# A change to a kernel

A Trainium2 kernel in raw Bass. Each change is traced through the code before it is run; then its result is given, and at the end why.

## The inputs

From the reference program:

~~~python
kernel_name = 'mk_adj_ffn_d2_adj_r2_1b211c'
~~~

The reference program's inputs, by name, type and shape:

~~~text
x: float32 [32, 256, 256]
adj: int32 [32, 256, 256]
L0_gnn_Wq: float32 [256, 256]
L0_gnn_bq: float32 [256]
L0_gnn_Wk: float32 [256, 256]
L0_gnn_bk: float32 [256]
L0_gnn_Wv: float32 [256, 256]
L0_gnn_bv: float32 [256]
L0_gnn_Wo: float32 [256, 256]
L0_gnn_bo: float32 [256]
L0_ffn_W_f: float32 [512, 256]
L0_ffn_b_f: float32 [256]
L0_ffn_W_i: float32 [512, 256]
L0_ffn_b_i: float32 [256]
L0_ffn_W_c: float32 [512, 256]
L0_ffn_b_c: float32 [256]
L0_ffn_W_o: float32 [512, 256]
L0_ffn_b_o: float32 [256]
L1_gnn_attn_w: float32 [3, 512]
L1_gnn_attn_b: float32 [3]
L1_gnn_W1: float32 [3, 256, 1024]
L1_gnn_b1: float32 [3, 1024]
L1_gnn_W2: float32 [3, 1024, 256]
L1_gnn_b2: float32 [3, 256]
L1_gnn_g1: float32 [3, 256]
L1_gnn_beta1: float32 [3, 256]
L1_gnn_g2: float32 [3, 256]
L1_gnn_beta2: float32 [3, 256]
L1_ffn_weight: float32 [256, 256]
~~~

## The kernel

This version passes the check below. Parts that the changes do not touch are left out, as marked.

~~~python
from contextlib import ExitStack
import numpy as np
import concourse.bass as bass
from concourse import mybir
F32 = mybir.dt.float32
F32R = mybir.dt.float32r
BF16 = mybir.dt.bfloat16
I32 = mybir.dt.int32
ALU = mybir.AluOpType
ACT = mybir.ActivationFunctionType
AX = mybir.AxisListType
P = 128
B, N, D = 32, 256, 256
NT = N // P
KC = D // P
H, HD = 8, 32
HG = P // HD
L = 3
FF = 4 * D
MC = FF // P
# ... lines 21 to 24 left out
HQ = D // Q
SEG = 2
# ... lines 27 to 30 left out
def after(eng, sem, value):
    if isinstance(value, int) and value <= 0:
        return
    eng.wait_ge(sem, value)
# ... lines 35 to 37 left out
def constants(nc, t):
    with ExitStack() as ctx:
        cleared, made, picks_cleared = (t.keep.enter_context(nc.semaphore(n)) for n in ("cleared", "made", "picks_cleared"))
        t.spent_sems += [cleared, made, picks_cleared]
        with nc.Block() as block:
# ... lines 43 to 55 left out
            def _(dve):
# ... lines 57 to 59 left out
                for k in BIAS_AT:
                    dve.tensor_copy(t.pick[k:k + Q, :].rearrange("k (j b) -> k j b", j=Q),
                                    t.ident[k:k + Q, k:k + Q].unsqueeze(2).broadcast_to((Q, Q, B)))
def attention_phase(nc, t, a, masks_out):
    with ExitStack() as ctx:
        def sb(name, shape, dt=F32):
            return ctx.enter_context(nc.sbuf_tensor("a_" + name, shape, dt))
# ... lines 67 to 71 left out
        wo = sb("wo", [P, KC, D])
        w_upper, w_rest = ([sb(f"w{n}_{part}", [P, KC, D], F32R) for n in "qkv"] for part in ("upper", "rest"))
        bq_col, bk_col, bqs_col, qscale = (sb(n, [P, w]) for n, w in (("bq", KC), ("bk", KC), ("bqs", KC), ("qscale", 1)))
        bv_row, bo_row = sb("bv_row", [P, D]), sb("bo_row", [P, D])
# ... lines 76 to 78 left out
        xn, xn2 = sb("xn", [P, NT, D]), sb("xn2", [P, NT, D])
        xnT_upper, xnT_rest = (sb(n, [P, KC, N], F32R) for n in ("xnT_upper", "xnT_rest"))
        qT, kT = (sb(n, [P, KC, N]) for n in ("qT", "kT"))
        v = sb("v", [P, NT, D])
        probs = [sb(f"probs{i}", [P, NT, N]) for i in range(PROBS)]
        probsT = [sb(f"probsT{i}", [P, NT, N]) for i in range(H)]
        wq, wk, wv = probsT[0:3]
# ... lines 86 to 122 left out
        def exists(b):
            return not isinstance(b, int) or 0 <= b < B
        with nc.Block() as block:
# ... lines 126 to 161 left out
            def _(pool):
# ... lines 163 to 179 left out
                def norm2(b):
                    pool.wait_ge(heads_ps, b + 2 if not isinstance(b, int) or b < B - 1 else B)
# ... lines 182 to 186 left out
                def spread_out(b):
                    pool.wait_ge(tiny_done, b + 1)
                    after(pool, heads_ps, b)
                    pool.tensor_tensor(spread[:, :, :, :],
                                       tiny_rden[:, :, :].rearrange("p h t -> p t h").unsqueeze(3).broadcast_to((P, NT, H, HD)),
                                       t.ones.unsqueeze(2).unsqueeze(3).broadcast_to((P, NT, H, HD)),
# ... lines 193 to 259 left out
            def _(act):
# ... lines 261 to 270 left out
                def late_out(b, h):
                    act.wait_ge(turned_ps, b * H + h + 1)
                    after(act, heads_ps, b)
                    act.activation(probsT[h][:, :, :], turn_bank[h % 2][:, :], ACT.Copy).then_inc(late_done, 1)
# ... lines 275 to 278 left out
                def xn2T_out(b):
                    act.wait_ge(xn2T_ps, b + 1)
                    bank = in_bank if isinstance(b, int) and b == B - 2 else head_bank
# ... lines 282 to 310 left out
            def _(dve):
# ... lines 312 to 337 left out
                def v_out(b):
                    dve.wait_ge(v_ps, b + 1)
                    dve.tensor_tensor(v[:, :, :], in_bank[:, :].rearrange("p (t d) -> p t d", t=NT),
                                      bv_row[:, :].unsqueeze(1).broadcast_to((P, NT, D)), ALU.add).then_inc(v_done, 1)
# ... lines 342 to 345 left out
                def early_out(b, h):
                    dve.wait_ge(turned_ps, b * H + h + 1)
                    after(dve, heads_ps, b)
                    dve.tensor_copy(probsT[h][:, :, :], turn_bank[h % 2][:, :]).then_inc(early_done, 1)
# ... lines 350 to 357 left out
                def gate(b):
                    dve.wait_ge(proj_ps, b + 1)
                    after(dve, xn2T_ps, b)
                    dve.tensor_tensor(gated[:, :, :], head_bank[:, :].rearrange("p (t d) -> p t d", t=NT),
                                      bo_row[:, :].unsqueeze(1).broadcast_to((P, NT, D)), ALU.add).then_inc(gated_done, 1)
# ... lines 363 to 438 left out
            def _(pe):
# ... lines 440 to 449 left out
                def turn_xn2(b):
                    pe.wait_ge(xn2_done, b + 1)
                    if isinstance(b, int) and b == B - 2:
# ... lines 453 to 455 left out
                    if isinstance(b, int) and b == B - 1:
# ... lines 457 to 460 left out
                def multiply(out, w, x, first, last):
                    (w_up, w_low), (x_up, x_low) = w, x
                    pe.matmul(out, w_up, x_up, start=first, stop=False)
# ... lines 464 to 481 left out
                def values(b):
                    if exists(b - 1):
                        pe.wait_ge(rden_done, b)
                    for it in range(NT):
                        for c in range(KC):
                            last = multiply(in_bank[:, it * D:(it + 1) * D],
# ... lines 488 to 514 left out
                def weigh(b):
# ... lines 516 to 519 left out
                    for g in range(KC):
                        for kt in range(NT):
                            for j in range(HG):
                                h = g * HG + j
                                pe.matmul(head_bank[j * HD:(j + 1) * HD, g * N:(g + 1) * N], v[:, kt, h * HD:(h + 1) * HD],
                                          probsT[h][:, kt, :], start=(kt == 0), stop=(kt == NT - 1), tile_position=(0, j * HD))
                    pe.wait_ge(spread_done, b + 1)
                    pe.wait_ge(k_done, (min(b + 2, B) if isinstance(b, int) else b + 2) * KC)
# ... lines 528 to 532 left out
                def project(b):
                    pe.wait_ge(heads_done, b + 1)
                    after(pe, xn2T_done, b if not isinstance(b, int) or b < B - 1 else B - 2)
                    for it in range(NT):
                        for c in range(KC):
                            last = pe.matmul(head_bank[:, it * D:(it + 1) * D], outT[:, c, it * P:(it + 1) * P],
# ... lines 539 to 578 left out
def load_lstm_weights(eng, t, a):
    for g, name in enumerate(("i", "c", "f", "o")):
        w, b = a[f"L0_ffn_W_{name}"], a[f"L0_ffn_b_{name}"]
        eng.dma_start(t.wx[:, :, g, :], w[0:D, :].rearrange("(c p) n -> p c n", p=P)).then_inc(t.lstm_weights_in, 16)
        rows = w[D:2 * D, :].rearrange("(j c d) n -> j d c n", j=Q, c=KC)
# ... lines 584 to 588 left out
def lstm_phase(nc, t, a, hidden):
    with ExitStack() as ctx:
        def sb(name, shape, dt=F32):
            return ctx.enter_context(nc.sbuf_tensor("l_" + name, shape, dt))
# ... lines 593 to 598 left out
        ic, f, to, og = sb("ic", [P, 2, HQ]), sb("f", [P, HQ]), sb("to", [P, HQ]), sb("og", [P, HQ])
# ... lines 600 to 608 left out
        STEPS = 2 * SEG
        with nc.Block() as block:
            @block.sync
            def _(sp):
                for spent in t.spent_sems:
                    sp.sem_clear(spent)
                with sp.Fori(0, N // STEPS) as s:
                    for half in range(2):
                        sp.wait_ge(h_done, s * STEPS + (half + 1) * SEG)
                        for j in range(Q):
                            sp.dma_start(hidden[:, bass.ds(s * STEPS + half * SEG, SEG), j * HQ:(j + 1) * HQ],
                                         hs[half][j * B:(j + 1) * B, :, :]).then_inc(stored[half], 16)
                for half in range(2):
                    sp.wait_ge(stored[half], N // STEPS * Q * 16)
# ... lines 623 to 629 left out
            def _(pe):
                def step(n, u):
                    parts = ((ic_bank[u % 2], slice(0, 2), ic_ps), (f_bank[u % 2], slice(2, 3), f_ps),
                             (o_bank[u % 2], slice(3, 4), o_ps))
# ... lines 634 to 673 left out
            def _(dve):
                def step(s, u):
                    n, half = s * STEPS + u, u // SEG
# ... lines 677 to 688 left out
                    if u % SEG == 0:
                        dve.wait_ge(stored[half], s * Q * 16)
                    dve.tensor_tensor(hs[half][:, u % SEG, :], og[:, :], tanh_c[:, :], ALU.mult).then_inc(h_done, 1)
                    dve.wait_ge(h_done, n + 1)
                    dve.transpose(hT[:, :, :], hs[half][:, u % SEG, :]).then_inc(hT_done, 1)
                dve.memset(cell[:, :], 0.0).then_inc(cell_done, 1)
                dve.memset(hT[:, :, :], 0.0).then_inc(hT_done, 1)
                with dve.Fori(0, N // STEPS) as s:
                    for u in range(STEPS):
                        step(s, u)
def gnn_phase(nc, t, a, hidden, masks, aside):
    with ExitStack() as ctx:
        def sb(name, shape, dt=F32):
            return ctx.enter_context(nc.sbuf_tensor("g_" + name, shape, dt))
        def ps(name):
            return ctx.enter_context(nc.psum_tensor("g_" + name, [P, 512], F32))
        def sem(name):
# ... lines 706 to 712 stand in the diff
            part = small[:, at:at + n]
            return part if len(shape) == 1 else part.rearrange("p (t w) -> p t w", w=shape[1])
        w1_upper, w1_rest = sb("w1_upper", [P, KC, FF], F32R), sb("w1_rest", [P, KC, FF], F32R)
        hT_upper, hT_rest = sb("hT_upper", [P, KC, N], F32R), sb("hT_rest", [P, KC, N], F32R)
        w2_at = nc.sbuf_base
        w2_rest, w2_upper = sb("w2_rest", [P, MC, D], F32R), sb("w2_upper", [P, MC, D], F32R)
        w2_raw = over("w2_raw", [P, MC, D], w2_at)
        aw = t.aw
        g1_row, beta1_row, b2_row, g2_row, beta2_row = (
            sb(n, [P, D]) for n in ("g1_row", "beta1_row", "b2_row", "g2_row", "beta2_row"))
        g1_col, beta1_col, b1_col, b1_shifted, ab_cols = tiny(KC), tiny(KC), tiny(MC), tiny(MC), tiny(L)
        warm = tiny(NT)
        parts = sb("parts", [P, 2, NT], F32R)
        upper, lower = parts[:, 0, :], parts[:, 1, :]
        knee, top, shift = tiny(NT), tiny(NT), tiny(NT)
        slopes = sb("slopes", [P, NT, N])
# ... lines 729 to 739 stand in the diff
            return kept.rearrange("p m d -> p (m d)").rearrange("p (c f) -> p c f", c=KC)
        stats1, mv1, veps1, minus1, rstd1, nb1 = (tiny(NT, w) for w in (6, 2, 1, 1, 1, 1))
        stats3, mv3, veps3, minus3, rstd3, nb3 = (tiny(NT, w) for w in (6, 2, 1, 1, 1, 1))
        stats2, mv2, veps2, minus2, rstd2, nb2 = (tiny(NT, w) for w in (6, 2, 1, 1, 1, 1))
        score_bank, turn_bank, agg_bank, ff_bank = ps("S"), ps("T"), ps("A"), ps("F")
        hidden_bank = [ps(f"H{q}") for q in range(MC // 2)]
        NB = MC // 2
        rows_in, cols_in, net_in, finish_in = sem("rows_in"), sem("cols_in"), sem("net_in"), sem("finish_in")
        ROWS_IN, COLS_IN, FINISH_IN = 3 * 16, 3 * 16, 2 * 16
        w1_in, aw_in, aw_first_in, hs_in, gmask_in = (sem(n) for n in ("w1_in", "aw_in", "aw_first_in", "hs_in", "gmask_in"))
        hs_first = [sem(f"hs_first{e}") for e in range(4)]
        extra_x, extra_stats, extra_mv, extra_veps, extra_rstd, extra_nb, extra_nodes, extra_done = (
            sem("extra_" + n) for n in ("x", "stats", "mv", "veps", "rstd", "nb", "nodes", "done"))
        (parts_done, scores_ps, slopes_done, top_done, shift_done, exp_done, rtotal_done, turned_ps, turned_done, agg_ps,
         pair_done, nodes_done) = (sem(n) for n in (
            "parts_done", "scores_ps", "slopes_done", "top_done", "shift_done", "exp_done", "rtotal_done", "turned_ps",
            "turned_done", "agg_ps", "pair_done", "nodes_done"))
        r1_done, stats1_done, mv1_done, veps1_done, rstd1_done, nb1_done, norm1_done = (
            sem(n) for n in ("r1_done", "stats1_done", "mv1_done", "veps1_done", "rstd1_done", "nb1_done", "norm1_done"))
        r2_done, stats2_done, mv2_done, veps2_done, rstd2_done, nb2_done, norm2_done, scaled_done = (
            sem(n) for n in ("r2_done", "stats2_done", "mv2_done", "veps2_done", "rstd2_done", "nb2_done", "norm2_done",
                             "scaled_done"))
        hg_done, h_done, hT_ps, hT_upper_done, hT_done, hidden_ps, gelu_done, ff_ps = (
            sem(n) for n in ("hg_done", "h_done", "hT_ps", "hT_upper_done", "hT_done", "hidden_ps", "gelu_done", "ff_ps"))
        w1_upper_done, w1_done, bias_ps, bias_done, ident_done = (
            sem(n) for n in ("w1_upper_done", "w1_done", "bias_ps", "bias_done", "ident_done"))
        sums_done, warm_done = sem("sums_done"), sem("warm_done")
        aside_out, aside_in = sem("aside_out"), sem("aside_in")
# ... lines 768 to 774 stand in the diff
            return len(ON_ACT[l])
# ... lines 776 to 784 stand in the diff
                earlier = lambda b: (l, b) if b >= 0 else ((l - 1, B + b) if l > 0 else None)
                beyond = lambda b: (l, b) if b < B else ((l + 1, b - B) if l < L - 1 else None)
                for b in range(3):
                    body((l, b + 3), (l, b + 2), (l, b + 1), (l, b), earlier(b - 1), earlier(b - 2))
                with eng.Fori(3, B - 4) as b:
                    body((l, b + 3), (l, b + 2), (l, b + 1), (l, b), (l, b - 1), (l, b - 2))
                for b in range(B - 4, B):
                    body(beyond(b + 3), beyond(b + 2), beyond(b + 1), (l, b), (l, b - 1), (l, b - 2))
            end((L - 1, B - 2), (L - 1, B - 1))
        def entering(now):
            l, b = now
            return b + 4 if l == 0 and (not isinstance(b, int) or b + 4 < B) else None
        def leaving(past):
            return past[1] if past and past[0] == L - 1 else None
        passed, pool_passed = sem("passed"), sem("pool_passed")
        with nc.Block() as block:
            @block.sync
            def _(sp):
                def load_hidden(e, done):
                    sp.dma_start(t.nodes[:, e, :, :], hidden[e].rearrange("(t p) d -> p t d", p=P)).then_inc(done, 16)
# ... lines 805 to 807 left out
                sp.dma_start(aw_first[:, :, :], a["L1_gnn_attn_w"][0].rearrange("(s d) -> s d", s=2).partition_broadcast(P)
                             ).then_inc(aw_first_in, 16)
                sp.dma_start(ab_cols[:, :], a["L1_gnn_attn_b"].partition_broadcast(P)).then_inc(aw_first_in, 16)
                for l in range(L):
# ... lines 812 to 833 left out
                    sp.dma_start(w2_raw[:, 0:MC // 2, :], w2_src[:, 0:MC // 2, :]).then_inc(w2_half_in, 16)
                    after(sp, ff_ps, l * B)
                    sp.dma_start(w2_raw[:, MC // 2:MC, :], w2_src[:, MC // 2:MC, :]).then_inc(net_in, 16)
# ... lines 837 to 839 left out
                    if l < L - 1:
                        after(sp, pair_done, 2 * l * B)
# ... lines 842 to 848 left out
                sp.wait_ge(pair_done, 2 * (L - 1) * B)
                sp.dma_start(t.aw[:, :, :], a["L1_ffn_weight"].rearrange("(c p) n -> p c n", p=P)).then_inc(t.ffn_weight_in, 16)
                sp.wait_ge(w1_done, 2 * L)
                sp.wait_ge(bias_done, L)
                sp.dma_start(lent, aside[:, :, :, :]).then_inc(aside_in, 16)
            @block.gpsimd
            def _(pool):
# ... lines 856 to 870 left out
                def residual(l, b):
                    n = l * B + b
                    if isinstance(b, int) and b == 0:
# ... lines 874 to 887 left out
                def scale(l, b):
# ... lines 889 to 891 left out
                    for it in range(NT):
                        last = pool.tensor_tensor(t.nodes[:, b, it, :], r2[:, it, :], g2_row[:, :], ALU.mult)
                    last.then_inc(scaled_done, 1)
                def move(l, b):
                    n = l * B + b
                    alone(pool, scaled_done, n + 1, pool_passed)
                    for it in range(NT):
                        last = pool.tensor_tensor(t.nodes[:, b, it, :], t.nodes[:, b, it, :], beta2_row[:, :], ALU.add)
                    last.then_inc(nodes_done, 1)
                def enter(e):
                    if isinstance(e, int) and e < 4:
# ... lines 903 to 905 left out
                    pool.tensor_tensor(t.x[:, e, :, :], t.x[:, e, :, :], t.nodes[:, e, :, :], ALU.add).then_inc(extra_x, 1)
                def leave(b):
                    pool.wait_ge(nodes_done, (L - 1) * B + b + 1)
                    if isinstance(b, int) and b >= B - LENT:
                        pool.wait_ge(aside_in, 16)
                    pool.tensor_tensor(t.x[:, b, :, :], t.x[:, b, :, :], t.nodes[:, b, :, :], ALU.add).then_inc(extra_x, 1)
                def start(later, soon, at):
                    for e in range(3):
                        enter(e)
                        rsqrt_extra(e)
                    enter(3)
                    rsqrt1(*at)
                    rsqrt_extra(3)
# ... lines 919 to 930 stand in the diff
                    if behind:
                        scale(*behind)
                        move(*behind)
                    if e is not None:
                        rsqrt_extra(e)
                    if gone is not None:
                        rsqrt_extra(B + gone)
                def end(past, at):
                    leave(past[1])
                    rsqrt2(*at)
                    rsqrt_extra(B + past[1])
                    scale(*at)
                    move(*at)
                    leave(at[1])
# ... lines 945 to 947 left out
            def _(act):
# ... lines 949 to 969 left out
                def feed(l, b, part):
                    n = l * B + b
                    if part[0] == 0:
                        if isinstance(b, int) and b == 0:
# ... lines 974 to 977 left out
                    for q in part:
                        act.wait_ge(hidden_ps, n * NB + q + 1)
                        for i in range(2):
                            last = act.activation(act_raw[:, 2 * q + i, :], hidden_bank[q][:, i * N:(i + 1) * N], ACT.Gelu,
                                                  bias=b1_shifted[:, 2 * q + i:2 * q + i + 1])
                        last.then_inc(gelu_done, 1)
                        if q in ON_ACT[l]:
                            act.wait_ge(gelu_done, n * NB + q + 1)
                            act.activation(act_upper[:, 2 * q:2 * q + 2, :], act_raw[:, 2 * q:2 * q + 2, :],
# ... lines 987 to 1001 left out
                def norm_extra(n, g):
                    act.wait_ge(extra_nb, n + 1)
                    for it in range(NT):
                        last = act.activation(t.nodes[:, g, it, :], t.x[:, g, it, :], ACT.Identity, bias=nb3[:, it, :],
                                              scale=rstd3[:, it, :])
                    last.then_inc(extra_nodes, 1)
                def w1_uppers(l, half):
                    act.wait_ge(w1_in, (l + 1) * 16)
                    act.wait_ge(cols_in, (l + 1) * COLS_IN)
                    after(act, hidden_ps, l * B * NB)
                    part = slice(half * FF // 2, (half + 1) * FF // 2)
                    for c in range(KC):
                        last = act.activation(w1_upper[:, c, part], w1_of(l)[:, c, part], ACT.Copy, scale=g1_col[:, c:c + 1])
# ... lines 1015 to 1021 stand in the diff
                    act.wait_ge(hT_ps, n + 1)
                    after(act, hidden_ps, n * NB)
                    act.activation(hT_upper[:, :, :], agg_bank[:, :], ACT.Copy).then_inc(hT_upper_done, 1)
                def start(later, soon, at):
                    act.dma_start(t.gmask[:, :], masks[0]).then_inc(gmask_in, 16)
                    norm_extra(0, 0)
                    slope(*at)
                    warm_up(*at)
                    attend(*at)
                    load_mask(*at)
                    norm_extra(1, 1)
# ... lines 1033 to 1042 left out
                def body(later, soon, ahead, now, behind, past):
                    gone = leaving(past)
                    crossing = ahead and now[0] < ahead[0]
# ... lines 1046 to 1048 left out
                    feed(*now, range(0, 2))
# ... lines 1050 to 1053 left out
                    if gone is not None and not (isinstance(gone, int) and gone == 0):
                        norm_extra(B + gone - 1, gone - 1)
                    if isinstance(now[1], int) and now[1] == 0:
                        w2_uppers(now[0], 1)
                    early = now[0] == 0 and not crossing
                    feed(*now, range(2, 3))
                    if early:
                        norm1(*ahead)
                    feed(*now, range(3, NB))
                    if crossing:
                        w1_uppers(ahead[0], 0)
                    if early:
                        hT_out(*ahead)
                    if ahead and not early:
                        norm1(*ahead)
                    if soon:
                        warm_up(*soon)
                    if ahead and not early:
                        hT_out(*ahead)
                    if crossing:
                        w1_uppers(ahead[0], 1)
                    if soon:
                        attend(*soon)
                    if crossing:
                        w2_uppers(ahead[0], 0)
                def end(past, at):
# ... lines 1080 to 1083 left out
                    act.wait_ge(gmask_in, (L * B + 1) * 16)
                walk(act, start, body, end)
            @block.vector
            def _(dve):
                def as_neighbour(l, b):
                    n = l * B + b
                    pair = t.pair[:, b, :, :]
                    if l == 0:
                        dve.wait_ge(extra_done, b + 1)
                    else:
                        dve.wait_ge(pair_done, 2 * (n - B + 1))
# ... lines 1095 to 1102 left out
                    for it in range(NT):
                        last = dve.tensor_tensor_reduce(out=slopes[:, it, :], in0=score_bank[:, it * N:(it + 1) * N],
                                                        in1=slopes[:, it, :], scale=1.0, scalar=-3.0e38, op0=ALU.add,
                                                        op1=ALU.max, accum_out=top[:, it:it + 1])
                    last.then_inc(top_done, 1)
                    dve.wait_ge(top_done, n + 1)
                    dve.tensor_scalar(shift[:, :], top[:, :], -1.0, None, ALU.mult).then_inc(shift_done, 1)
                def reciprocals(l, b):
                    n = l * B + b
                    dve.wait_ge(exp_done, n + 1)
                    dve.reciprocal(rtotal[:, :], total[:, :]).then_inc(rtotal_done, 1)
                def turned(l, b):
                    n = l * B + b
                    dve.wait_ge(turned_ps, n + 1)
                    after(dve, agg_ps, n)
                    dve.tensor_copy(probsT[:, :, :], turn_bank[:, :]).then_inc(turned_done, 1)
                def aggregated(l, b):
                    n = l * B + b
                    dve.wait_ge(agg_ps, n + 1)
                    dve.wait_ge(rtotal_done, n + 1)
                    after(dve, hT_ps, n)
                    after(dve, hg_done, n)
                    for it in range(NT):
                        last = dve.scalar_tensor_tensor(out=r1[:, it, :], in0=agg_bank[:, it * D:(it + 1) * D],
                                                        scalar=rtotal[:, it:it + 1], in1=t.nodes[:, b, it, :],
                                                        op0=ALU.mult, op1=ALU.add)
                    last.then_inc(r1_done, 1)
                    alone(dve, r1_done, n + 1, passed)
                    for it in range(NT):
                        last = dve.bn_stats(stats1[:, it, :], r1[:, it, :])
                    last.then_inc(stats1_done, 1)
                    alone(dve, stats1_done, n + 1, passed)
                    for it in range(NT):
                        last = dve.bn_aggr(mv1[:, it, :], stats1[:, it, :])
                    last.then_inc(mv1_done, 1)
                def split_hT(l, b):
                    n = l * B + b
                    dve.wait_ge(hT_upper_done, n + 1)
                    dve.tensor_tensor(hT_rest[:, :, :], agg_bank[:, :].rearrange("p (c n) -> p c n", c=KC),
                                      hT_upper[:, :, :].bitcast(F32), ALU.subtract).then_inc(hT_done, 1)
                def split_w1(l, half):
                    dve.wait_ge(w1_upper_done, 2 * l + half + 1)
                    part = slice(half * FF // 2, (half + 1) * FF // 2)
                    for c in range(KC):
                        last = dve.scalar_tensor_tensor(out=w1_rest[:, c, part], in0=w1_of(l)[:, c, part],
                                                        scalar=g1_col[:, c:c + 1], in1=w1_upper[:, c, part].bitcast(F32),
                                                        op0=ALU.mult, op1=ALU.subtract)
# ... lines 1150 to 1156 stand in the diff
                    n = l * B + b
                    for q in part:
                        span = slice(2 * q, 2 * q + 2)
                        on_act = sum(k < q for k in ON_ACT[l])
                        if q in ON_ACT[l]:
                            dve.wait_ge(upper_by_act, before(l, act_uppers) + b * act_uppers(l) + on_act + 1)
# ... lines 1163 to 1169 stand in the diff
                    dve.wait_ge(bias_ps, l + 1)
                    after(dve, gelu_done, l * B * NB)
                    dve.tensor_tensor(b1_shifted[:, :], turn_bank[:, 0:MC], b1_col[:, :], ALU.add).then_inc(bias_done, 1)
                def feed(l, b):
                    n = l * B + b
                    dve.wait_ge(ff_ps, n + 1)
                    dve.wait_ge(h_done, n + 1)
                    after(dve, scaled_done, n)
                    dve.tensor_tensor(r2[:, :, :], ff_bank[:, :].rearrange("p (t d) -> p t d", t=NT), h[:, :, :],
                                      ALU.add).then_inc(r2_done, 1)
                def stats2_of(l, b):
                    n = l * B + b
                    alone(dve, r2_done, n + 1, passed)
                    for it in range(NT):
                        last = dve.bn_stats(stats2[:, it, :], r2[:, it, :])
                    last.then_inc(stats2_done, 1)
                def moments2(l, b):
                    n = l * B + b
                    alone(dve, stats2_done, n + 1, passed)
                    for it in range(NT):
                        last = dve.bn_aggr(mv2[:, it, :], stats2[:, it, :])
# ... lines 1191 to 1197 stand in the diff
                def next_pair(l, b, s):
                    n = l * B + b
                    dve.wait_ge(nodes_done, n + 1)
                    dve.wait_ge(aw_in, (l + 1) * 16)
                    dve.wait_ge(parts_done, 2 * n + 2)
                    pairs(b, aw, s).then_inc(pair_done, 1)
                def pair_entered(e, s):
                    dve.wait_ge(extra_nodes, e + 1)
                    last = pairs(e, aw_first, s)
                    if s == 1:
                        last.then_inc(extra_done, 1)
                def moments_extra(n, g):
# ... lines 1210 to 1217 left out
                def most_left(n, g):
                    dve.wait_ge(extra_nodes, n + 1)
                    dve.tensor_reduce(t.mosts[:, bass.ds(g, 1)], t.nodes[:, g, :, :], AX.XY, ALU.max,
                                      apply_absolute_value=True).then_inc(extra_done, 1)
                def start(later, soon, at):
                    dve.tensor_copy(t.ident_r[:, :], t.ident[:, :]).then_inc(ident_done, 1)
                    moments_extra(0, 0)
                    dve.wait_ge(aw_first_in, 2 * 16)
                    pair_entered(0, 0)
                    pair_entered(0, 1)
                    as_neighbour(*at)
                    moments_extra(1, 1)
                    largest(*at)
                    reciprocals(*at)
                    moments_extra(2, 2)
                    turned(*at)
                    pair_entered(1, 0)
                    pair_entered(1, 1)
                    as_neighbour(*soon)
                    split_w1(0, 0)
                    aggregated(*at)
                    pair_entered(2, 0)
                    pair_entered(2, 1)
                    largest(*soon)
                    as_neighbour(*later)
                    split_w1(0, 1)
                    shift_bias(0)
                    split_hT(*at)
                    moments_extra(3, 3)
                    split_w2(0, 0)
                def body(later, soon, ahead, now, behind, past):
                    l, b = now
                    e, gone = entering(now), leaving(past)
                    crossing = ahead and l < ahead[0]
                    first = isinstance(b, int) and b == 0
                    pairing = past and gone is None
                    if behind:
                        feed(*behind)
                        stats2_of(*behind)
                    if ahead:
# ... lines 1258 to 1265 stand in the diff
                        reciprocals(*ahead)
                        aggregated(*ahead)
                    split_act(l, b, range(1, 2))
                    entered = later and later[0] == 0
                    if entered:
                        pair_entered(later[1], 0)
                        pair_entered(later[1], 1)
                        as_neighbour(*later)
                    if first:
                        split_w2(l, 1)
                    split_act(l, b, range(2, 3))
                    if later and not entered:
                        as_neighbour(*later)
                    split_act(l, b, range(3, NB))
                    if crossing:
                        split_w1(ahead[0], 0)
                    if e is not None:
                        moments_extra(e, e)
                    if gone is not None:
                        if not (isinstance(gone, int) and gone == 0):
                            most_left(B + gone - 1, gone - 1)
                        moments_extra(B + gone, gone)
                    if pairing and not crossing and not entered:
                        next_pair(*past, 0)
                    if ahead:
                        split_hT(*ahead)
                    if crossing:
                        split_w1(ahead[0], 1)
                        shift_bias(ahead[0])
# ... lines 1295 to 1299 left out
                    if crossing:
                        split_w2(ahead[0], 0)
# ... lines 1302 to 1312 left out
            def _(pe):
                def scores(l, b):
# ... lines 1315 to 1320 left out
                    for k in range(2):
                        for jt in range(NT):
                            last = pe.matmul(score_bank[:, :].rearrange("p (t s j) -> p t s j", t=NT, s=NT)[:, :, jt, :],
                                             parts[:, k, jt:jt + 1].broadcast_to((P, P)),
                                             t.ident_r[:, :].unsqueeze(1).broadcast_to((P, NT, P)), start=False, stop=True,
                                             skip_group_check=True)
                    last.then_inc(scores_ps, 1)
                def turn_probs(l, b):
                    n = l * B + b
                    pe.wait_ge(exp_done, n + 1)
                    if isinstance(b, int) and b == 1:
# ... lines 1332 to 1337 left out
                def aggregate(l, b):
# ... lines 1339 to 1341 left out
                    for it in range(NT):
                        for jt in range(NT):
                            last = pe.matmul(agg_bank[:, it * D:(it + 1) * D], probsT[:, jt, it * P:(it + 1) * P],
                                             t.nodes[:, b, jt, :], start=(jt == 0), stop=(jt == NT - 1))
# ... lines 1346 to 1354 left out
                def shift_bias(l):
# ... lines 1356 to 1358 left out
                    for m in range(MC):
# ... lines 1360 to 1363 left out
                def up(l, b, chunks):
                    n = l * B + b
                    if chunks[0] == 0:
                        pe.wait_ge(hT_done, n + 1)
                        after(pe, gelu_done, n * NB)
                    if isinstance(b, int) and b == 0 and chunks[0] % (MC // 2) == 0:
                        pe.wait_ge(w1_done, 2 * l + chunks[0] // (MC // 2) + 1)
                    for m in chunks:
                        for c in range(KC):
                            for k, (w, x) in enumerate(((w1_upper, hT_upper), (w1_upper, hT_rest), (w1_rest, hT_upper))):
                                last = pe.matmul(hidden_bank[m // 2][:, m % 2 * N:(m % 2 + 1) * N],
                                                 w[:, c, m * P:(m + 1) * P], x[:, c, :], start=(c == 0 and k == 0),
                                                 stop=(c == KC - 1 and k == 2))
                        if m % 2 == 1:
                            last.then_inc(hidden_ps, 1)
                def down(l, b, chunks):
                    n = l * B + b
                    if chunks[0] == 0:
# ... lines 1382 to 1400 stand in the diff
                                                 start=(m == 0 and it == 0 and k == 0),
                                                 stop=(m == MC - 1 and k == len(products) - 1), skip_group_check=True)
                        if isinstance(b, int) and b == B - 1 and l < L - 1 and m == MC // 2 - 1:
                            last.then_inc(half_ps, 1)
                        if m == MC - 1:
                            last.then_inc(ff_ps, 1)
                def start(later, soon, at):
                    pe.wait_ge(ident_done, 1)
                    scores(*at)
                    turn_probs(*at)
                    aggregate(*at)
                    scores(*soon)
# ... lines 1413 to 1419 stand in the diff
                    if ahead:
                        turn_probs(*ahead)
# ... lines 1422 to 1432 stand in the diff
                    if ahead and now[0] < ahead[0]:
                        shift_bias(ahead[0])
                walk(pe, start, body, lambda past, at: None)
def last_phase(nc, t, a, out):
    STEP = float(2 ** 20)
    LEAST = 1.5 * 2 ** 14
    EXPONENT, HALF = 0x7F800000, 0x00400000
    U32, U16 = mybir.dt.uint32, mybir.dt.uint16
    with ExitStack() as ctx:
        def sb(name, shape, dt=F32):
            return ctx.enter_context(nc.sbuf_tensor("q_" + name, shape, dt))
# ... lines 1444 to 1446 left out
        wstep, wsum = (sb(n, [P, KC, D]) for n in ("wstep", "wsum"))
        wq = sb("wq", [P, KC, D], BF16)
# ... lines 1449 to 1451 left out
        val, total = ([sb(f"{n}{i}", [P, NT, D]) for i in range(2)] for n in ("val", "total"))
        power_of, step_of = ([sb(f"{n}{i}", [P, NT, D], BF16) for i in range(2)] for n in ("power", "step"))
        xqT = [sb(f"xqT{i}", [P, KC, N], BF16) for i in range(2)]
        product, res = ([sb(f"{n}{i}", [P, NT, D]) for i in range(2)] for n in ("product", "res"))
# ... lines 1456 to 1464 left out
        def staggered(eng, early, late):
            early(0, 0)
            with eng.Fori(0, G - 1) as g:
                early(g, 1)
                late(g, 0)
                early(g + 1, 0)
                late(g, 1)
            early(G - 1, 1)
            late(G - 1, 0)
            late(G - 1, 1)
        with nc.Block() as block:
# ... lines 1476 to 1484 left out
            def _(pool):
# ... lines 1486 to 1488 left out
                with pool.Fori(0, G) as g:
                    for i in range(2):
                        pool.wait_ge(product_done[i], g + 1)
                        pool.wait_ge(stored[i], g * 16)
                        pool.tensor_tensor(res[i][:, :, :], product[i][:, :, :], t.x[:, g * 2 + i, :, :], ALU.add).then_inc(res_done[i], 1)
            @block.scalar
            def _(act):
# ... lines 1496 to 1499 left out
                def rescale(g, i):
                    act.wait_ge(out_ps[i], g + 1)
                    act.wait_ge(res_done[i], g)
                    act.activation(product[i][:, :, :], out_bank[i][:, :].rearrange("p (t d) -> p t d", t=NT), ACT.Identity,
# ... lines 1504 to 1508 left out
            def _(pe):
# ... lines 1510 to 1519 left out
                def multiply(g, i):
                    pe.wait_ge(turned_done[i], g + 1)
                    pe.wait_ge(product_done[i], g)
                    for it in range(NT):
                        for c in range(KC):
                            last = pe.matmul(out_bank[i][:, it * D:(it + 1) * D], xqT[i][:, c, it * P:(it + 1) * P],
# ... lines 1526 to 1531 left out
            def _(dve):
                def quantise(g):
                    for i in range(2):
                        dve.wait_ge(sum_done[i], g)
                        dve.tensor_scalar(val[i][:, :, :], t.nodes[:, g * 2 + i, :, :], scale[:, 0:1], FP8_MAX, ALU.mult,
# ... lines 1537 to 1582 left out
def build_program(nc, a, out):
    hidden = nc.dram_tensor("hidden", (B, N, D), F32, kind="Internal").ap()
    masks = nc.dram_tensor("masks", (B, P, NT * N), BF16, kind="Internal").ap()
    aside = nc.dram_tensor("aside", (P, LENT, NT, D), F32, kind="Internal").ap()
    t = Shared()
    with ExitStack() as ctx:
        def sb(name, shape, dt=F32):
            return ctx.enter_context(nc.sbuf_tensor(name, shape, dt))
        t.x = sb("x", [P, B, NT, D])
        t.seq = sb("seq", [P, KC, N, B])
        t.nodes = t.seq[:, :, :, :].rearrange("p c n b -> p (c n b)").rearrange("p (g t d) -> p g t d", g=B, t=NT)
# ... lines 1594 to 1598 left out
        small = sb("eps_power", [P, 3, NT])
        t.eps, t.power, t.minus = small[:, 0, :], small[:, 1, :], small[:, 2, :]
        t.ident_r = sb("ident_r", [P, P], F32R)
        with ExitStack() as lstm:
# ... lines 1603 to 1608 left out
            t.wx, t.wh = (lstm.enter_context(nc.sbuf_tensor(n, [P, KC, GATES, D], F32)) for n in ("wx", "wh"))
# ... lines 1610 to 1612 left out
        t.aw = sb("aw", [P, 2, D])
# ... lines 1614 to 1620 left out
def kernel(**inputs):
# ... lines 1622 to 1631 left out
    out = nc.dram_tensor("out_0_dram", (B, N, D), F32, kind="ExternalOutput").ap()
# ... lines 1633 to 1635 left out
~~~

## The check

Each version is built for the chip and then run in the instruction-level simulator with its race detector on. The run must end, and the outputs must be finite and agree with the reference within bounds. A version can fail by a data race, a semaphore race, a deadlock, NaN or inf, wrong values, a read of memory that it has not written, or a refusal by the build. The simulator fills memory that was never written with NaN and refuses most reads of bytes that still belong to an earlier tile.

## Change 1, to the kernel above

~~~diff
--- before.py
+++ after.py
@@ -706,7 +706,7 @@
             return ctx.enter_context(nc.semaphore("g_" + name))
         def over(name, shape, at):
             return nc.alloc_sbuf_tensor_at("g_" + name, shape, F32, offset=at)
-        small, used = sb("small", [P, 112]), []
+        small, used = sb("small", [P, 116]), []
         def tiny(*shape):
             n, at = int(np.prod(shape)), sum(used)
             used.append(n)
@@ -729,11 +729,11 @@
         probs, probsT = sb("probs", [P, NT, N]), sb("probsT", [P, NT, N])
         total, rtotal = tiny(NT), tiny(NT)
         r1, h, r2 = (sb(n, [P, NT, D]) for n in ("r1", "h", "r2"))
-        product = [sb(f"product{s}", [P, NT, D]) for s in range(2)]
+        unread = tiny(2, NT)
+        aw_first = sb("aw_first", [P, NT, D])
         act_at = nc.sbuf_base
         act_rest, act_upper = sb("act_rest", [P, MC, N], F32R), sb("act_upper", [P, MC, N], F32R)
         act_raw = over("act_raw", [P, MC, N], act_at)
-        aw_first = over("aw_first", [P, NT, D], act_at + 4 * MC * N)
         lent = t.x[:, B - LENT:B, :, :]
         def w1_of(l):
             kept = act_raw[:, :, :] if l == 0 else lent.rearrange("p g t d -> p (g t) d")
@@ -768,7 +768,6 @@
         half_ps, w2_half_in, w2_upper_done, w2_done = (sem(n) for n in ("half_ps", "w2_half_in", "w2_upper_done", "w2_done"))
         upper_by_act, upper_by_dve, act_done = (sem(n) for n in ("upper_by_act", "upper_by_dve", "act_done"))
         ON_ACT = ((1, 2, 3), (1, 3), (3,))
-        FIRST = (1, 0, 0)
         def before(l, per_graph):
             return B * sum(per_graph(k) for k in range(l))
         def act_uppers(l):
@@ -776,9 +775,9 @@
         def dve_uppers(l):
             return banks(l) - len(ON_ACT[l])
         def banks(l):
-            return NB - FIRST[l]
-        def w2_part(l, half):
-            return slice(max(half * MC // 2, 2 * FIRST[l]), (half + 1) * MC // 2)
+            return NB
+        def w2_part(half):
+            return slice(half * MC // 2, (half + 1) * MC // 2)
         def walk(eng, start, body, end):
             start((0, 2), (0, 1), (0, 0))
             for l in range(L):
@@ -919,12 +918,12 @@
                 def body(later, soon, ahead, now, behind, past):
                     e, gone = entering(now), leaving(past)
                     residual(*now)
+                    if gone is not None:
+                        leave(gone)
                     if behind:
                         rsqrt2(*behind)
                     if e is not None:
                         enter(e)
-                    if gone is not None:
-                        leave(gone)
                     residual_end(*now)
                     if ahead:
                         rsqrt1(*ahead)
@@ -1015,7 +1014,7 @@
                     last.then_inc(w1_upper_done, 1)
                 def w2_uppers(l, half):
                     act.wait_ge((w2_half_in, net_in)[half], (l + 1) * 16)
-                    part = w2_part(l, half)
+                    part = w2_part(half)
                     act.activation(w2_upper[:, part, :], w2_raw[:, part, :], ACT.Copy).then_inc(w2_upper_done, 1)
                 def hT_out(l, b):
                     n = l * B + b
@@ -1150,7 +1149,7 @@
                     last.then_inc(w1_done, 1)
                 def split_w2(l, half):
                     dve.wait_ge(w2_upper_done, 2 * l + half + 1)
-                    part = w2_part(l, half)
+                    part = w2_part(half)
                     dve.tensor_tensor(w2_rest[:, part, :], w2_raw[:, part, :], w2_upper[:, part, :].bitcast(F32),
                                       ALU.subtract).then_inc(w2_done, 1)
                 def split_act(l, b, part):
@@ -1163,7 +1162,7 @@
                         else:
                             dve.wait_ge(gelu_done, n * NB + q + 1)
                             dve.tensor_copy(act_upper[:, span, :], act_raw[:, span, :]).then_inc(upper_by_dve, 1)
-                            dve.wait_ge(upper_by_dve, before(l, dve_uppers) + b * dve_uppers(l) + q - FIRST[l] - on_act + 1)
+                            dve.wait_ge(upper_by_dve, before(l, dve_uppers) + b * dve_uppers(l) + q - on_act + 1)
                         dve.tensor_tensor(act_rest[:, span, :], act_raw[:, span, :], act_upper[:, span, :].bitcast(F32),
                                           ALU.subtract).then_inc(act_done, 1)
                 def shift_bias(l):
@@ -1191,7 +1190,7 @@
                     last.then_inc(mv2_done, 1)
                 def pairs(b, weights, s):
                     for it in range(NT):
-                        last = dve.scalar_tensor_tensor(out=product[s][:, it, :], in0=t.nodes[:, b, it, :], scalar=1.0,
+                        last = dve.scalar_tensor_tensor(out=unread[:, s, it:it + 1].broadcast_to((P, D)), in0=t.nodes[:, b, it, :], scalar=1.0,
                                                         in1=weights[:, s, :], op0=ALU.mult, op1=ALU.mult,
                                                         accum_out=t.pair[:, b, it, s:s + 1])
                     return last
@@ -1258,8 +1257,7 @@
                         turned(*ahead)
                     if behind:
                         moments2(*behind)
-                    if FIRST[l] == 0:
-                        split_act(l, b, range(0, 1))
+                    split_act(l, b, range(0, 1))
                     if soon:
                         largest(*soon)
                     if ahead:
@@ -1382,19 +1380,11 @@
                         after(pe, r2_done, n)
                     for m in chunks:
                         first = isinstance(b, int) and b == 0
-                        q = m // 2
-                        if q >= FIRST[l]:
-                            if m % 2 == 0:
-                                pe.wait_ge(act_done, before(l, banks) + b * banks(l) + q - FIRST[l] + 1)
-                            if first and q in (FIRST[l], NB // 2):
-                                pe.wait_ge(w2_done, 2 * l + q // (NB // 2) + 1)
-                            products = ((act_upper, w2_upper), (act_rest, w2_upper), (act_upper, w2_rest))
-                        else:
-                            if m % 2 == 0:
-                                pe.wait_ge(gelu_done, n * NB + q + 1)
-                            if first and m == 0:
-                                pe.wait_ge(w2_half_in, 16)
-                            products = ((act_raw, w2_raw),)
+                        if m % 2 == 0:
+                            pe.wait_ge(act_done, n * NB + m // 2 + 1)
+                        if first and m % (MC // 2) == 0:
+                            pe.wait_ge(w2_done, 2 * l + m // (MC // 2) + 1)
+                        products = ((act_upper, w2_upper), (act_rest, w2_upper), (act_upper, w2_rest))
                         for it in range(NT):
                             for k, (x, w) in enumerate(products):
                                 last = pe.matmul(ff_bank[:, it * D:(it + 1) * D], x[:, m, it * P:(it + 1) * P], w[:, m, :],
@@ -1413,7 +1403,6 @@
                     shift_bias(0)
                     turn_h(*at)
                 def body(later, soon, ahead, now, behind, past):
-                    early = 2 * FIRST[now[0]]
                     if soon:
                         scores(*soon)
                     up(*now, range(0, 2))
@@ -1422,11 +1411,9 @@
                     up(*now, range(2, 4))
                     if ahead:
                         aggregate(*ahead)
-                    if early:
-                        down(*now, range(0, early))
                     up(*now, range(4, MC))
-                    turning = 4 if early else 6
-                    down(*now, range(early, turning))
+                    turning = 4 if now[0] == 0 and ahead[0] == 0 else 6
+                    down(*now, range(0, turning))
                     if ahead:
                         turn_h(*ahead)
                     down(*now, range(turning, MC))
~~~

### Trace

1. Hunks in order.
 - `small` grows from 112 to 116 columns.
 - `product` (two [P, NT, D] tensors) goes and `unread = tiny(2, NT)` comes. `aw_first` becomes its own [P, NT, D] tensor instead of lying at `act_at + 4 * MC * N`.
 - `FIRST` goes. `banks(l)` returns `NB`, and `w2_part(half)` covers whole halves.
 - Pool `body`: `leave(gone)` moves ahead of `rsqrt2(*behind)`.
 - `w2_uppers` and `split_w2` call the new `w2_part`.
 - `split_act`: the `upper_by_dve` wait loses `- FIRST[l]`.
 - `pairs` writes `unread[:, s, it:it + 1].broadcast_to((P, D))`.
 - DVE `body` runs `split_act` for q = 0 in every layer.
 - PE `down`: one set of three products; waits on `act_done` and `w2_done`.
 - PE `body`: the early `down` goes, and `turning` is 4 inside layer 0 and 6 elsewhere.

2. Does `small` hold the tiny parts? With KC = 2, MC = 8, L = 3, NT = 2: columns 2+2+8+8+3 = 23; `warm` makes 25; `knee`, `top`, `shift` make 31; `total`, `rtotal` make 35; `unread` makes 39. Three statistics groups of 12+4+2+2+2+2 = 24 add 72, giving 111. The limit is 116, so every slice is inside.

3. Space: `product` took 2 x 2048 = 4096 bytes per partition. `aw_first` takes 2048 and `small` 16 more. The phase shrinks by about 2,000 bytes. `act_at = nc.sbuf_base` is still taken directly before `act_rest`, so `act_raw` still coincides with `act_rest`.

4. `aw_first`: it is written by the DMA with `.then_inc(aw_first_in, 16)`, and DVE reads it after `dve.wait_ge(aw_first_in, 2 * 16)` in `start`. The name is bound before use and the shape matches `weights[:, s, :]`. Nothing else uses its bytes in this phase, so the former overlap with `act_upper` disappears.

5. `unread` as an output: `tiny(2, NT)` gives [P, 2, 2]; the slice is [P, 1], broadcast to [P, 256] with step 0. Is the operand legal? `parts[:, k, jt:jt + 1].broadcast_to((P, P))` shows that the slicing and broadcast build for an input; a step-0 output has no printed precedent. The Trainium skill says the number of writes must match the destination pattern; this pattern promises 256 elements and the operation makes 256. The partition comes from dim 0 and the address is 4-byte aligned in SBUF. The skill's warning about a repeated destination is about DMA, and this is a Vector instruction. No line reads `unread`, so which write stays last is irrelevant. The wanted result goes through `accum_out=t.pair[...]`, unchanged. The four (s, it) pairs use four different words, and only DVE writes them. What remains is whether the builder takes a step-0 output, on which the skill says nothing against.

6. Is a full-size `product` read anywhere? The printed phase uses it only as the `out` of `pairs`; the `product` in `last_phase` is another tensor.

7. `upper_by_dve` counts. Layer 0: `ON_ACT` is (1, 2, 3), so DVE makes one upper per graph, q = 0. Graph 0 waits for 0+0+0-0+1 = 1, graph 1 for 2, graph 31 for 32. Layer 1: `before` is 32, two per graph. Graph 0 waits 33 at q = 0, and at q = 2 with `on_act` 1 it waits 34. Layer 2: `before` is 96, three per graph; q = 0, 1, 2 wait 97, 98, 99. Each equals the increments made so far by that queue.

8. `upper_by_act`: three per graph in layer 0, waited as 3b + 1, 3b + 2, 3b + 3 for q = 1, 2, 3. These are unchanged and correct.

9. `act_done`: `split_act` now increments four times per graph in order q = 0, 1, 2, 3. PE waits `n * NB + m // 2 + 1`. Graph 0: 1 to 4. Graph 32 (layer 1, b = 0): 129 to 132, and 32 x 4 = 128 came before. The counts agree.

10. `w2_done`: `split_w2(0, 0)` in `start`, `split_w2(l, 1)` in the first body, `split_w2(ahead[0], 0)` at a crossing. PE at b = 0 waits 2l + 1 at m = 0 and 2l + 2 at m = 4. Layer 1: 3 and 4. The removed `w2_half_in` wait is covered through `w2_uppers` to `w2_upper_done` to `w2_done`. Chunks 0 and 1 of layer 0 are now split as well, because `w2_part(0)` is slice(0, 4).

11. In-place split for q = 0 of layer 0: DVE waits `gelu_done` n*4 + 1, copies to `act_upper[:, 0:2]`, waits for that copy, then subtracts into `act_rest`, which has the address of `act_raw`. The removed PE read of `act_raw` had been ordered by `gelu_done`; PE no longer reads raw data, so the in-place write cannot disturb it. Could `act_upper` be overwritten while PE reads graph n-1? The ACT guard before reusing `act_raw` is in the left-out lines 974 to 977. DVE itself runs `feed(*behind)` first, with `dve.wait_ge(ff_ps, n + 1)` for graph n-1, so all products of n-1 are finished before `split_act` of n. That line closes it.

12. Layer 0 weights of w1 lie in `act_raw`. DVE executes `split_w1(0, 1)` in `start`, before the first body, and ACT's guard at b = 0 is left out; no earlier gelu write is added.

13. `ff_bank`: `start` is true only at m = 0, it = 0, k = 0. By the Trainium skill's PSUM account the bits of the whole bank clear there, so it = 1 overwrites first and then accumulates. Every later product adds. The wait `after(pe, r2_done, n)` at chunk 0 remains.

14. Deadlock in layer 0: PE does `up` 0-2, `turn_probs`, `up` 2-4, `aggregate`, `up` 4-8, `down` 0-4, `turn_h`. `down` 0-4 needs `split_act` 0 and 1. DVE puts q = 0 after `turned` (PE has turned by then) and q = 1 after `aggregated`, which needs `agg_ps`, issued by PE before `up` 4. ACT's gelu of q = 0 and 1 needs nothing of PE in this body later than `up` 0-4. `norm1(*ahead)` on ACT follows q = 2, whose `up` precedes `down`. No cycle.

15. Crossing from layer 0: b = 31 has ahead (1, 0), so `turning` is 6. `down` 4-6 needs `act_done` of q = 2; DVE reaches it before `split_w1` and `split_hT`, and ACT does gelu 2 and 3 before its crossing work. That is the order layer 1 to 2 uses. Is `ahead[0]` ever evaluated on None? `ahead` is None only in layer 2, where `now[0] == 0` stops the test.

16. `half_ps` still fires on the last matmul of m = 3 at b = 31. The Trainium skill states that matmuls complete in program order, so the first half of `w2_rest` and `w2_upper` has been read by then.

17. Pool `leave(gone)` moved: it waits `nodes_done` 2*32 + gone + 1. At now = (2, b), gone = b-2, and `move` of b-2 ran in the preceding body when it was `behind`. First trip b = 2: value 65, delivered in body b = 1. The wait is on the same queue but already issued. For lent graphs it also waits `aside_in`, which depends on `w1_done`, `bias_done` and `pair_done`, none needing this body's `rsqrt2`. `enter` happens only in layer 0 and `leave` only in layer 2, so the `extra_x` order stays.

18. Weighing: counts, waits and order agree across all layers, and no fault is found in the printed lines. The riskiest new access is the step-0 output of `pairs`; it is closed by nothing reading `unread` and by `accum_out` carrying the result, with legality at the builder the residual doubt. For the newly split bank, `dve.wait_ge(ff_ps, n + 1)` in `feed` closes reuse of `act_upper`. The forecast is a pass.

Verdict before the run: it passes the check (chance of passing: 82 in 100).

### Result

The version was refused by the build.

~~~text
AssertionError: TensorScalarPtr output 0 (g_small): the access pattern [[116, 128], [0, 256]] ([step, count] pairs, steps in elements) names some elements more than once. No semaphore wait can go between two writes of one instruction, and bass does not define which of them stays (an accumulating DMA loses additions). Name each element once, or split the instruction into several, each waiting for the one before to complete.
  line 782, in walk: start((0, 2), (0, 1), (0, 0))
  line 1225, in start: pair_entered(0, 0)
  line 1205, in pair_entered: last = pairs(e, aw_first, s)
  line 1193, in pairs: last = dve.scalar_tensor_tensor(out=unread[:, s, it:it + 1].broadcast_to((P, D)), in0=t.nodes[:, b, it, :], scalar=1.0,
~~~

## Trying a fix

The message names output 0 of `pairs`, in `g_small`: `[116, 128]` is the partition step of `small` and its 128 partitions, and `[0, 256]` is `broadcast_to((P, D))` of one word of `unread`. Each instruction so names one element 256 times, and the build forbids that even though nothing reads it. Step 5 raised the builder's acceptance but left it open. The line setting it off is the new `out=` in `pairs`; no other printed output is broadcast. Without added waits or drains, a repair needs 256 distinct elements for each of the four (s, it) pairs, since the two instructions of `pairs`, and s = 0 and s = 1 in `pair_entered`, run without a wait on each other. BF16 scratch gives these in 2048 bytes. With the 2048 of `aw_first` that is exactly the old `product` space, whereas F32 scratch would need 2048 more.

~~~diff
--- before.py
+++ after.py
@@ -707,5 +707,5 @@
         def over(name, shape, at):
             return nc.alloc_sbuf_tensor_at("g_" + name, shape, F32, offset=at)
-        small, used = sb("small", [P, 116]), []
+        small, used = sb("small", [P, 112]), []
         def tiny(*shape):
             n, at = int(np.prod(shape)), sum(used)
@@ -730,5 +730,5 @@
         total, rtotal = tiny(NT), tiny(NT)
         r1, h, r2 = (sb(n, [P, NT, D]) for n in ("r1", "h", "r2"))
-        unread = tiny(2, NT)
+        unread = [sb(f"unread{s}", [P, NT, D], BF16) for s in range(2)]
         aw_first = sb("aw_first", [P, NT, D])
         act_at = nc.sbuf_base
@@ -1191,5 +1191,5 @@
                 def pairs(b, weights, s):
                     for it in range(NT):
-                        last = dve.scalar_tensor_tensor(out=unread[:, s, it:it + 1].broadcast_to((P, D)), in0=t.nodes[:, b, it, :], scalar=1.0,
+                        last = dve.scalar_tensor_tensor(out=unread[s][:, it, :], in0=t.nodes[:, b, it, :], scalar=1.0,
                                                         in1=weights[:, s, :], op0=ALU.mult, op1=ALU.mult,
                                                         accum_out=t.pair[:, b, it, s:s + 1])
~~~

Every output of `pairs` now names 256 different elements, with the same four-way separation as the old `product`. Tiny parts use 107 of 112 columns, and the phase takes as many bytes as before change 1. The new risk is that `accum_out` must sum the fp32 products before the discarded output is rounded to BF16; otherwise the pair scores lose precision. A fault hidden behind the early build refusal is also possible, though the traced counts agree. A pass is likely. Chance of passing: 80 in 100.

The patched version passed the check.

The run confirms that the build takes the new output and that the outputs stay within bounds; the patched version was not run on a chip. The patch cures the fault. It gives up the four-word scratch for 2048 bytes, while `aw_first` keeps its own space and `FIRST` stays gone. The run does not show whether `accum_out` sums before the BF16 rounding, only that the results were accepted. Whether F32 scratch would have fitted was not tested.

## Why change 1 failed

The deciding rule comes from the message: an instruction output must name each element once, because no semaphore wait can go between two writes of one instruction. It asks nothing about later reads, so an output that nobody reads is refused as well. Before the change, `out=product[s][:, it, :]` kept the rule with 256 distinct elements per partition in each instruction.

On a chip. The build refuses this version, so no program exists and nothing reaches a chip.

The trace in hindsight. Step 5 went wrong. It tested the count, the alignment and the absence of readers, then left open "whether the builder takes a step-0 output". The precedent it cites, `parts[:, k, jt:jt + 1].broadcast_to((P, P))`, is a matmul input, where repeating a source is harmless. The warning about repeated destinations was set aside as concerning DMA, although its reason, that no wait can go between two writes of one DMA, fits a Vector output equally.

Step 18 then called the access closed by "nothing reading `unread`", which answers a question about values and not one about legality. It named legality at the builder as the residual doubt and still forecast a pass.

The column count of step 2 holds, and in the patched version the four columns of `unread` drop out of it.

To carry over. When a change turns an output into a scratch target by broadcasting a small slice, check that the output pattern names each element once. A broadcast that is accepted as an input is no precedent, and an unread result does not make the output legal.
